# A change to a kernel

A Trainium2 kernel in raw Bass. Each change is traced through the code before it is run; then its result is given, and at the end why.

## The kernel

This version passes the check below. Parts that the changes do not touch are left out, as marked.

~~~python
from contextlib import ExitStack
import concourse.bass as bass
from concourse import mybir
ALU = mybir.AluOpType
# ... lines 5 to 11 stand in the diff
DH = 64
TOPK = 2
class Group:
    def __init__(self, reg, off=0):
        self.reg, self.off = reg, off
    def __add__(self, n):
        return Group(self.reg, self.off + n)
    def count(self, per, k):
        fixed = self.off * per + k
        return fixed if self.reg is None else self.reg * per + fixed
    def index(self):
        return self.count(1, 0)
def wait(eng, sem, g, per, k):
    v = g.count(per, k)
    if not isinstance(v, int) or v > 0:
        eng.wait_ge(sem, v)
def wait_apart(eng, sem, g, per, k, passed):
    wait(eng, sem, g, per, k)
    eng.sem_inc(passed, 1)
def audio_tower_kernel(nc, x, gamma, beta, tok_w, tok_b, w_qkv, w_out, b_out, sh_gate, sh_up, sh_down,
                       rt_gate, rt_up, rt_down, router_w, routing_bias, out):
    B, N, D = x.shape
    KEEP = int(N * 0.7)
    GB = 4
    NG = B // GB
    TOK = GB * KEEP
    NT = 3
    TT = TOK // NT
    D1 = 128
    D2 = D - D1
    INNER = HEADS * DH
    E = rt_gate.shape[0]
    NE = E + 1
    I = sh_gate.shape[1]
    IC = I // 128
    HC = NE * IC
    QK = 2 * INNER // 128
    OC = INNER // 128
    HU = 4
    UNITS = GB * HEADS // HU
# ... lines 52 to 62 stand in the diff
             if b * KEEP < (t + 1) * TT and (b + 1) * KEEP > t * TT]
    NP = len(PAIRS)
    with ExitStack() as ctx:
        def sb(name, shape, dt=F32):
            return ctx.enter_context(nc.sbuf_tensor(name, shape, dt))
        def sem(name):
            return ctx.enter_context(nc.semaphore(name))
        w_hi = sb("w_hi", [128, 2, WC], F32R)
        w_lo = sb("w_lo", [128, 2, WC], F32R)
        w_down = sb("w_down", [128, NE, IC, D])
        w_o = sb("w_o", [128, OC, D])
        w_router = sb("w_router", [128, E, D])
        ident = sb("ident", [128, 128])
# ... lines 76 to 83 stand in the diff
        neg_half = sb("neg_half", [128, GB])
        eps = sb("eps", [128, GB])
        xt = sb("xt", [N, GB, D])
        xc = sb("xc", [N, GB, D])
        bst = sb("bst", [N, GB, 6])
        mv = sb("mv", [N, GB, 2])
        rstd = sb("rstd", [N, GB])
        neg_mean = sb("neg_mean", [N, GB])
# ... lines 92 to 98 stand in the diff
        acc = sb("acc", [TT, NT, D])
        xn = sb("xn", [TT, NT, D])
        xs = sb("xs", [TT, NT, 3 * 128], F32R)
# ... lines 102 to 104 left out
        xT = sb("xT", [128, 3, TOK], F32R)
        yT = sb("yT", [128, 3, TOK], F32R)
        qk = sb("qk", [128, QK, TOK])
        oT = qk[:, 0:OC, :]
        v1 = sb("v1", [KEEP, GB, HEADS, VW])
        def pairs_of(u):
            return [divmod(HU * (u // 2) + i, PH) for i in range(HU)]
        p = sb("p", [KEEP, 2, HU, KEEP])
# ... lines 113 to 123 stand in the diff
        pr = sb("pr", [TT, NT, E])
        cmp = sb("cmp", [TT, NT, 6])
        keep = sb("keep", [TT, NT, E])
        den = sb("den", [TT, NT, 2])
        rden = sb("rden", [TT, NT])
        cw = sb("cw", [TT, NT, E])
        ps = ctx.enter_context(nc.psum_tensor("ps", [128, 8, 512], F32))
        GU0 = 4
# ... lines 132 to 144 stand in the diff
            return ps[0:parts, k, 0:cols]
        DVE_OUT = [n for n in range(NPR) if n % 4 == 3]
        ACT_OUT = [n for n in range(NPR) if n % 4 != 3]
        def copied(eng, g, n):
            d, a = sum(m <= n for m in DVE_OUT), sum(m <= n for m in ACT_OUT)
            wait(eng, S["prj_a"], g, len(ACT_OUT), a)
            wait(eng, S["prj_d"], g, len(DVE_OUT), d)
        TERMS = [("lo", 0, 0), ("hi", 0, 2), ("lo", 1, 1), ("hi", 1, 1), ("hi", 0, 0)]
        half = {"hi": w_hi, "lo": w_lo}
        CS = 4 * NT
        block = ctx.enter_context(nc.Block())
# ... lines 156 to 162 stand in the diff
                sp.dma_start(xt[:, :, :], src.rearrange("b n d -> n b d")).then_inc(S["ld_x"], 16)
            def load_piece(k):
                if k >= 2:
                    if k - 2 < NPQ:
                        sp.wait_ge(S["w_los_d"], k - 1)
# ... lines 168 to 174 stand in the diff
                    parts = [(gt, 0, I), (up, I, 2 * I)]
                for w, a, b in parts:
                    sp.dma_start(stage[:, k % 2, 0, a:b], w[0:D1, :]).then_inc(S[f"ld_w{k % 2}"], 16)
# ... lines 178 to 197 stand in the diff
                load_piece(k)
            sp.dma_start(w_o[:, :, :], w_out.rearrange("(c p) d -> p c d", p=128)).then_inc(S["ld_small"], 16)
            sp.dma_start(w_down[:, 0, :, :], sh_down.rearrange("(c p) d -> p c d", p=128)).then_inc(S["ld_small"], 16)
# ... lines 201 to 216 stand in the diff
            step(Group(None, NG - 2), True, True, False)
            step(Group(None, NG - 1), True, False, False)
            store(Group(None, NG - 1))
            sp.wait_ge(S["st_out"], 16 * NG)
        @block.tensor
        def _(pe):
            mm = nc.tensor.matmul
            def rank_rows(g):
                wait(pe, S["f_score"], g, 1, 1)
                wait(pe, S["xev_d"], g + -1, 1, 1)
                for b in range(GB):
# ... lines 228 to 247 stand in the diff
                        last = mm(ps[:, banks[k], t * TT:(t + 1) * TT], xs[:, t, 128 * k:128 * (k + 1)].bitcast(F32),
                                  ident[0:TT, 0:TT], start=True, stop=True, is_transpose=True)
                    last.then_inc(done, 1)
# ... lines 251 to 257 stand in the diff
                wait(pe, S["xev_d"], g, 1, 1)
                for n in range(NPR):
                    bk = GU0 + n % 4
                    if n < 4:
                        wait(pe, S["comb"], g + -2, CS, CS)
                    else:
                        m = n - 4
                        if m in DVE_OUT:
# ... lines 266 to 297 stand in the diff
                    wait(pe, S["ssub"], g, UNITS, u - 1)
                r = DH * (u % 2)
                for i, (b, c) in enumerate(pairs_of(u)):
                    last = mm(ps[0:KEEP, u % 2, i * KEEP:(i + 1) * KEEP], qk[r:r + DH, c, KEEP * b:KEEP * (b + 1)],
                              qk[r:r + DH, QK // 2 + c, KEEP * b:KEEP * (b + 1)], start=True, stop=True)
                last.then_inc(S["s_pe"], 1)
            def transpose_p(g, u):
                wait(pe, S["sexp"], g, UNITS, u + 1)
                if u > 0:
                    wait(pe, S["pte"], g, UNITS, u)
                for k in range(HU):
                    last = mm(ps[0:KEEP, 2, k * KEEP:(k + 1) * KEEP], p[:, u % 2, k, :], ident[0:KEEP, 0:KEEP],
                              start=True, stop=True, is_transpose=True)
                last.then_inc(S["t_pe"], 1)
# ... lines 312 to 320 stand in the diff
                    last = mm(ps[0:KEEP, 3, i * VW:(i + 1) * VW], pT[:, u % 2, i, :], v1[:, b, 2 * c + u % 2, :],
                              start=True, stop=True)
                last.then_inc(S["pv_pe"], 1)
            def gate_up(g, c, projected):
                if c == 0:
                    wait(pe, S["yev_a"], g, 2, 2)
                    wait(pe, S["yev_d"], g, 1, 1)
                    if g.reg is None and g.off == 0:
                        pe.wait_ge(S["w_his"], NPW)
# ... lines 330 to 337 left out
                for up in range(2):
                    dst = bank(GU0 + 2 * (c % 2) + up, 128, TOK)
                    c0 = 3 * INNER + e * 2 * I + up * I + 128 * ic
                    for k, (hl, wc, xk) in enumerate(TERMS):
                        last = mm(dst, half[hl][:, wc, c0:c0 + 128], yT[:, xk, :], start=(k == 0), stop=(k == 4))
                    last.then_inc(S["up_pe" if up else "gate_pe"], 1)
            def down(g, n):
                t, pair = divmod(n, 2)
                if n == 0:
                    wait(pe, S["hts"], g, HC, HC)
                    if g.reg is None and g.off == 0:
                        pe.wait_ge(S["ld_small"], 16 * (1 + NE))
                if n >= 4:
                    wait(pe, S["comb"], g, CS, 2 * (n - 3))
                for e in range(2):
                    for c in range(IC):
                        ex = 2 * pair + e
                        last = mm(ps[0:TT, GU0 + n % 4, D * e:D * (e + 1)], hT[:, ex * IC + c, TT * t:TT * (t + 1)],
                                  w_down[:, ex, c, :], start=(c == 0), stop=(c == IC - 1))
                last.then_inc(S["dn_pe"], 1)
            def out_to_features(g, c):
# ... lines 359 to 363 left out
                for b in range(GB):
                    last = mm(ps[:, c % 2, KEEP * b:KEEP * (b + 1)], o[:, b * PH + c, :],
                              ident[0:KEEP, 0:KEEP], start=True, stop=True, is_transpose=True)
                last.then_inc(S["ot_pe"], 1)
            def project_out(g, nxt):
# ... lines 369 to 374 left out
                for t in range(NT):
                    dst = ps[0:TT, 1, t * D:(t + 1) * D] if t < NT - 1 else ps[0:TT, 2, 0:D]
                    for c in range(OC):
                        last = mm(dst, oT[:, c, TT * t:TT * (t + 1)], w_o[:, c, :], start=(c == 0), stop=(c == OC - 1))
                    if t >= NT - 2:
                        last.then_inc(S["wo_pe"], 1)
            def experts_to_features(g):
                wait(pe, S["y_hi"], g, 1, 1)
                wait(pe, S["y_lo"], g, 1, 1)
                to_features((2, 0, 1), S["yt_pe"])
            def step(g, ffn, nxt, nxt2, attn=True):
# ... lines 386 to 410 stand in the diff
                    project_out(g, nxt)
                if nxt:
                    project(g + 1, g + 2 if nxt2 else None, g)
                elif attn:
                    experts_to_features(g)
# ... lines 416 to 422 stand in the diff
            with pe.Fori(1, NG - 2) as i:
                step(Group(i), True, True, True)
            step(Group(None, NG - 2), True, True, False)
            step(Group(None, NG - 1), True, False, False)
            step(Group(None, NG), True, False, False, attn=False)
        @block.scalar
        def _(act):
            af = nc.scalar.activation
# ... lines 431 to 443 stand in the diff
                af(xs[:, :, 0:D], xn[:, :, :], ACT.Copy).then_inc(S["x_hi"], 1)
            def high_part_experts(g, nxt):
                wait(act, S["y_norm"], g, 1, 1)
                if nxt:
                    wait(act, S["xt_pe"], g + 1, 3, 3)
                af(xs[:, :, 0:D], xn[:, :, :], ACT.Copy).then_inc(S["y_hi"], 1)
            def centre(g):
                wait(act, S["f_negmu"], g, 1, 1)
                wait(act, S["f_dot"], g, GB, 0)
                for b in range(GB):
                    af(xc[:, b, :], xt[:, b, :], ACT.Identity, bias=neg_mean[:, b:b + 1]).then_inc(S["f_xc"], 1)
            def features(dst, k, bk, src, g, done):
                wait(act, src, g, 3, k + 1)
# ... lines 457 to 468 stand in the diff
                af(v, v, ACT.Exp, scale=SCALE).then_inc(S["sexp"], 1)
            def copy_pT(g, u):
                wait(act, S["t_pe"], g, UNITS, u + 1)
                if u >= 2:
                    wait(act, S["pv_pe"], g, UNITS, u - 1)
                af(pT[:, u % 2, :, :], bank(2, KEEP, HU * KEEP).rearrange("q (a n) -> q a n", a=HU),
                   ACT.Copy).then_inc(S["pte"], 1)
# ... lines 476 to 480 left out
            def out_features(g, c):
                wait(act, S["ot_pe"], g, OC, c + 1)
                af(oT[:, c, :], bank(c % 2, 128, TOK), ACT.Copy).then_inc(S["oev_a"], 1)
            def router_exp(g):
                wait(act, S["rz"], g, 1, 1)
                af(ez[:, :, :], z[:, :, :], ACT.Exp, scale=-1.0).then_inc(S["rexp"], 1)
            def step(g, ffn, nxt, nxt2, attn=True):
                for s in range(UNITS + 1):
                    if ffn and s >= 1:
                        tanh_gate(g + -1, s - 1)
                    if attn and s < UNITS:
# ... lines 492 to 499 stand in the diff
                if nxt:
# ... lines 501 to 523 stand in the diff
            first = Group(None)
            split_weights(0)
# ... lines 526 to 540 stand in the diff
            step(Group(None, NG - 2), True, True, False)
            step(Group(None, NG - 1), True, False, False)
            step(Group(None, NG), True, False, False, attn=False)
        @block.vector
        def _(dve):
# ... lines 546 to 553 stand in the diff
                    v.bn_stats(bst[:, b, :], xt[:, b, :]).then_inc(S["f_bn"], 1)
                wait(dve, S["f_bn"], g, GB, GB)
                wait_apart(dve, S["f_eps"], g, 1, 0, S["passed_d"])
# ... lines 557 to 571 left out
            def rank(g, b):
# ... lines 573 to 576 left out
                v.tensor_scalar(junk[:, 0, :], row, s, None, ALU.is_gt, ALU.add,
                                accum_out=rk[:, 0, b:b + 1]).then_inc(S["f_rank"], 1)
                wait(dve, S["f_rank"], g, 2 * GB, 2 * b)
                v.scalar_tensor_tensor(out=junk[:, 1, :], in0=row, scalar=s, in1=earlier[:, :], op0=ALU.is_equal,
                                       op1=ALU.mult, accum_out=rk[:, 1, b:b + 1]).then_inc(S["f_rank"], 1)
            def masks(g):
                wait(dve, S["f_rank"], g, 2 * GB, 2 * GB)
                v.tensor_tensor(rk[:, 2, :], rk[:, 0, :], rk[:, 1, :], ALU.add).then_inc(S["f_rk"], 1)
                wait(dve, S["f_rk"], g, 3, 1)
                v.tensor_scalar(rk[:, 3, :], rk[:, 2, :], float(KEEP), 4096.0, ALU.is_ge, ALU.mult).then_inc(S["f_rk"], 1)
# ... lines 587 to 598 stand in the diff
                wait_apart(dve, S[k + "_bn"], g, NT, NT, S["passed_d"])
                for t in range(NT):
                    v.bn_aggr(lmv[:, t, :], lst[:, t, :]).then_inc(S[k + "_aggr"], 1)
            def normalise(src, g, k, other, split):
# ... lines 603 to 605 left out
                for t in range(NT):
                    last = v.tensor_scalar(xn[:, t, :], src[:, t, :], lmv[:, t, 0:1], lrs[:, t:t + 1],
                                           ALU.subtract, ALU.mult)
                last.then_inc(S[k + "_norm"], 1)
            def features(dst, bk, src, g, done):
                wait(dve, src, g, 3, 2)
# ... lines 612 to 623 stand in the diff
                                AX_X, ALU.max).then_inc(S["smax"], 1)
            def shift_scores(g, u):
                wait(dve, S["smax"], g, UNITS, u + 1)
                if u >= 2:
                    wait(dve, S["t_pe"], g, UNITS, u - 1)
                v.tensor_tensor(p[:, u % 2, :, :], bank(u % 2, KEEP, HU * KEEP).rearrange("q (a m) -> q a m", a=HU),
                                mx[:, u % 2, :].unsqueeze(2).to_broadcast([KEEP, HU, KEEP]),
                                ALU.subtract).then_inc(S["ssub"], 1)
            def row_sums(g, u):
                wait(dve, S["pv_pe"], g, UNITS, u + 1)
                s = bank(3, KEEP, HU * VW).rearrange("q (a d) -> q a d", a=HU)
                v.reciprocal(rsum[:, u % 2, :], s[:, :, DH]).then_inc(S["orec"], 1)
            def normalise_out(g, u):
# ... lines 637 to 643 stand in the diff
                                ALU.mult).then_inc(S["onm"], 1)
            def gated(g, c):
# ... lines 646 to 655 left out
            def out_features(g, c):
                wait(dve, S["ot_pe"], g, OC, c + 1)
                v.tensor_copy(oT[:, c, :], bank(c % 2, 128, TOK)).then_inc(S["oev_d"], 1)
            def combine(g, n):
                t, pair = divmod(n, 2)
                if n == 0:
                    wait(dve, S["cws"], g, 1, 1)
                    wait(dve, S["st_out"], g, 16, 0)
                wait(dve, S["dn_pe"], g, 2 * NT, n + 1)
                bk = ps[0:TT, GU0 + n % 4, :]
                a = acc[:, t, :]
                def mine(k):
                    wait(dve, S["comb"], g, CS, 4 * t + k)
                if pair == 0:
                    v.tensor_tensor(a, bk[:, 0:D], h2[:, t, :], ALU.add).then_inc(S["comb"], 1)
                    mine(1)
                    v.scalar_tensor_tensor(out=a, in0=bk[:, D:2 * D], scalar=cw[:, t, 0:1], in1=a, op0=ALU.mult,
                                           op1=ALU.add).then_inc(S["comb"], 1)
                else:
                    mine(2)
                    v.scalar_tensor_tensor(out=a, in0=bk[:, 0:D], scalar=cw[:, t, 1:2], in1=a, op0=ALU.mult,
                                           op1=ALU.add).then_inc(S["comb"], 1)
                    mine(3)
                    v.scalar_tensor_tensor(out=a, in0=bk[:, D:2 * D], scalar=cw[:, t, 2:3], in1=a, op0=ALU.mult,
                                           op1=ALU.add).then_inc(S["comb"], 1)
# ... lines 681 to 709 left out
            def step(g, ffn, nxt, nxt2, attn=True):
                for s in range(UNITS + 1):
# ... lines 712 to 724 left out
                    if attn and s < UNITS:
                        row_max(g, s)
                    if ffn and s >= 2:
# ... lines 728 to 733 stand in the diff
                    gated(g + -1, HC - 1)
                if attn:
                    normalise_out(g, UNITS - 2)
                if ffn:
                    hidden(g + -1, HC - 1)
                if attn:
                    row_sums(g, UNITS - 1)
                    normalise_out(g, UNITS - 1)
# ... lines 742 to 748 stand in the diff
                if ffn:
                    combine(g + -1, 1)
                if nxt:
                    normalise(h, g + 1, "x", "y", g + -1)
                if ffn:
                    combine(g + -1, 2)
                if attn:
# ... lines 756 to 771 stand in the diff
                    residual(g)
                    ln_stats(h2, g, "y")
                if nxt:
                    projected(g + 1, 3)
# ... lines 776 to 793 left out
                if nxt:
                    projected(g + 1, 15)
                if attn:
# ... lines 797 to 804 stand in the diff
                                   op1=ALU.add, accum_out=score0[:, 0:1]).then_inc(S["c_bw"], 1)
            dve.wait_ge(S["c_bw"], 1)
            v.tensor_tensor(score0[:, 0:1], score0[:, 0:1], score0[:, 1:2], ALU.add).then_inc(S["c_s0"], 1)
            first = Group(None)
            dve.wait_ge(S["ld_bias"], 48)
# ... lines 810 to 814 left out
            dve.wait_ge(S["c_s0"], 1)
            score_stats(first)
# ... lines 817 to 829 stand in the diff
            features(xT, 3, S["xt_pe"], first, S["xev_d"])
            score_dots(first + 1)
            for n in DVE_OUT:
# ... lines 833 to 844 left out
        def _(pool):
            q = nc.gpsimd
            q.memset(ident[:, :], 0.0).then_inc(S["c_ident"], 1)
            q.memset(earlier[:, :], 1.0).then_inc(S["c_mask"], 1)
# ... lines 849 to 851 left out
            q.affine_select(out=ident[:, :], in_=ident[:, :], compare_op=ALU.not_equal, fill=1.0, base=0,
                            pattern=[[-1, 128]], channel_multiplier=1).then_inc(S["c_ident"], 1)
            pool.wait_ge(S["c_mask"], 1)
            q.affine_select(out=earlier[:, :], in_=earlier[:, :], compare_op=ALU.is_gt, fill=0.0, base=0,
                            pattern=[[-1, N]], channel_multiplier=1).then_inc(S["c_mask"], 1)
# ... lines 857 to 864 stand in the diff
                wait(pool, S["f_scale"], g, 1, 0)
                q.tensor_tensor(rstd[:, :], mv[:, :, 1], eps[0:N, 0:GB], ALU.add).then_inc(S["f_eps"], 1)
                wait(pool, S["f_eps"], g, 1, 1)
                q.tensor_tensor(rstd[:, :], rstd[:, :], neg_half[0:N, 0:GB], ALU.pow).then_inc(S["f_rstd"], 1)
            def ln_rstd(g, k):
                wait(pool, S[k + "_aggr"], g, NT, NT)
                q.tensor_tensor(lrs[:, :], lmv[:, :, 1], eps[0:TT, 0:NT], ALU.add).then_inc(S[k + "_eps"], 1)
                wait(pool, S[k + "_eps"], g, 1, 1)
                q.tensor_tensor(lrs[:, :], lrs[:, :], neg_half[0:TT, 0:NT], ALU.pow).then_inc(S[k + "_rstd"], 1)
            def low_part(g, k):
                wait(pool, S[k + "_hi"], g, 1, 1)
# ... lines 876 to 883 stand in the diff
            def router_pick(g):
                wait(pool, S["rprob"], g, 1, 1)
                wait(pool, S["comb"], g, CS, 0)
# ... lines 887 to 889 left out
                q.tensor_tensor(cmp[:, :, 2], p1, p2, ALU.subtract).then_inc(S["rcmp"], 1)
                wait_apart(pool, S["rcmp"], g, 4, 1, S["passed_p"])
# ... lines 892 to 903 left out
                q.tensor_tensor(den[:, :, 0], keep[:, :, 0], keep[:, :, 1], ALU.add).then_inc(S["rkeep"], 1)
                wait(pool, S["rkeep"], g, 4, 3)
                q.tensor_tensor(den[:, :, 1], den[:, :, 0], keep[:, :, 2], ALU.add).then_inc(S["rkeep"], 1)
                wait(pool, S["rden_s"], g, 1, 1)
                q.tensor_tensor(cw[:, :, :], keep[:, :, :], rden[:, :].unsqueeze(2).to_broadcast([TT, NT, E]),
# ... lines 909 to 922 stand in the diff
                    ln_rstd(g, "y")
                if nxt:
                    residual_bias(g + 1)
                if attn:
                    low_part(g, "y")
# ... lines 928 to 939 stand in the diff
            step(Group(None, NG - 2), True, True, False)
            step(Group(None, NG - 1), True, False, False)
            step(Group(None, NG), True, False, False, attn=False)
# ... lines 943 to 963 left out
~~~

## The check

Each version is built for the chip and then run in the instruction-level simulator with its race detector on. The run must end, and the outputs must be finite and agree with the reference within bounds. A version can fail by a data race, a semaphore race, a deadlock, NaN or inf, wrong values, a read of memory that it has not written, or a refusal by the build. The simulator fills memory that was never written with NaN and refuses most reads of bytes that still belong to an earlier tile.

## Change 1, to the kernel above

~~~diff
--- before.py
+++ after.py
@@ -5,7 +5,9 @@
 ACT = mybir.ActivationFunctionType
 F32 = mybir.dt.float32
 F32R = mybir.dt.float32r
+F16 = mybir.dt.float16
 I16 = mybir.dt.int16
+U32 = mybir.dt.uint32
 AX_X = mybir.AxisListType.X
 LN_EPS = 1e-5
 HEADS = 12
@@ -52,11 +54,13 @@
     PH = HEADS // 2
     VH = INNER // 2
     VW = DH + 1
-    NPR = QK + 2 * GB
+    NV = 2 * NT
+    NPR = NV + QK
     WC = 3 * INNER + NE * 2 * I
     PIECE = 768
     NPQ = 3 * INNER // PIECE
     NPW = WC // PIECE
+    PIECES = [2, 0, 1] + list(range(NPQ, NPW))
     SCALE = DH ** -0.5
     assert TOK % NT == 0 and TOK <= 512 and NE * IC == UNITS and 2 * I == PIECE and E == 3 and TOPK == 2
     PAIRS = [(b, t) for b in range(GB) for t in range(NT)
@@ -76,8 +80,7 @@
         earlier = sb("earlier", [N, N])
         place = sb("place", [N, NP, TT], I16)
         gw = sb("gw", [128, D])
-        brow = sb("brow", [128, D])
-        wrow = sb("wrow", [128, D])
+        token = sb("token", [N, GB], F16)
         bias_o = sb("bias_o", [128, D])
         bias_r = sb("bias_r", [128, E])
         score0 = sb("score0", [128, 2])
@@ -92,7 +95,9 @@
         score = sb("score", [N, 3, GB])
         junk = sb("junk", [N, 2, N])
         rk = sb("rk", [N, 4, GB])
-        mask = sb("mask", [N, NP, TT])
+        row0 = sb("row0", [TT, NT])
+        idx = sb("idx", [TT, NT], U32)
+        mask = sb("mask", [N, NP, TT], F16)
         h = sb("h", [TT, NT, D])
         hb = sb("hb", [TT, NT, D])
         h2 = sb("h2", [TT, NT, D])
@@ -113,11 +118,16 @@
         pT = sb("pT", [KEEP, 2, HU, KEEP])
         mx = sb("mx", [KEEP, 2, HU])
         rsum = sb("rsum", [KEEP, 2, HU])
-        o = sb("o", [KEEP, GB * PH, 2 * DH])
+        o_v = sb("o_v", [128, GB * PH * 2 * DH])
+        o = o_v[0:KEEP, :].rearrange("q (n d) -> q n d", d=2 * DH)
+        vt = o_v[0:TT, 0:NT * HEADS * VW].rearrange("q (t n) -> q t n", t=NT)
+        vth = o_v[0:TT, 0:NT * HEADS * VW].rearrange("q (t a d) -> q t a d", t=NT, a=HEADS)
         hT = sb("hT", [128, HC, TOK])
         th = sb("th", [128, 2, TOK])
         stage = hT[:, :, :].rearrange("p c n -> p (c n)")[:, 0:4 * PIECE].rearrange(
             "p (r a n) -> p r a n", r=2, a=2)
+        spare = hT[:, :, :].rearrange("p c n -> p (c n)")[:, 4 * PIECE:4 * PIECE + 2 * D]
+        wrow, brow = spare[:, 0:D], spare[:, D:2 * D]
         z = sb("z", [TT, NT, E])
         rjunk = sb("rjunk", [TT, E, D])
         ez = sb("ez", [TT, NT, E])
@@ -132,13 +142,13 @@
         names = """ld_const ld_bias ld_w0 ld_w1 ld_x st_out ld_small
             c_ident c_mask c_ones c_neg c_gw c_bw c_s0 c_rw w_his w_los_d w_los_p
             f_bn f_aggr f_negmu f_eps f_rstd f_xc f_dot f_scale f_score f_bc f_rank f_rk f_mask
-            sel hev hbs
+            f_sel f_row f_idx ld_h ld_v v_ones hbs
             x_bn x_aggr x_eps x_rstd x_norm x_hi x_lo
             y_bn y_aggr y_eps y_rstd y_norm y_hi y_lo
             xt_pe xev_a xev_d prj prj_a prj_d
             s_pe smax ssub sexp t_pe pte pv_pe orec onm ot_pe oev_a oev_d wo_pe h2s
             yt_pe yev_a yev_d gate_pe up_pe tanhs silus hts dn_pe comb
-            passed_d passed_p
+            passed_d passed_p passed_s
             rdot rz rexp rone rprob rcmp rkeep rden_s cws""".split()
         S = {n: sem("s_" + n) for n in names}
         def bank(k, parts, cols):
@@ -156,7 +166,7 @@
         @block.sync
         def _(sp):
             def bcast(dst, src, done):
-                sp.dma_start(dst[:, :], src.partition_broadcast(128)).then_inc(S[done], 16)
+                sp.dma_start(dst, src.partition_broadcast(128)).then_inc(S[done], 16)
             def load_x(g):
                 v = g.index()
                 src = x[v * GB:v * GB + GB] if isinstance(v, int) else x[bass.ds(v * GB, GB), :, :]
@@ -168,7 +178,8 @@
                     else:
                         sp.wait_ge(S["w_los_p"], k - 1 - NPQ)
                 if k < NPQ:
-                    parts = [(w_qkv[:, PIECE * k:PIECE * (k + 1)], 0, PIECE)]
+                    c = PIECES[k]
+                    parts = [(w_qkv[:, PIECE * c:PIECE * (c + 1)], 0, PIECE)]
                 else:
                     e = k - NPQ
                     gt, up = (sh_gate, sh_up) if e == 0 else (rt_gate[e - 1], rt_up[e - 1])
@@ -178,20 +189,20 @@
                     sp.dma_start(stage[0:D2, k % 2, 1, a:b], w[D1:D, :]).then_inc(S[f"ld_w{k % 2}"], 16)
                     sp.dma_start(stage[D2:2 * D2, k % 2, 1, a:b], w[D1:D, :]).then_inc(S[f"ld_w{k % 2}"], 16)
             def store(g):
-                sp.wait_ge(S["comb"], g.count(CS, CS))
+                wait_apart(sp, S["comb"], g, CS, CS, S["passed_s"])
                 v = g.index()
                 flat = out.rearrange("b k d -> (b k) d")
                 dst = flat[v * TOK:(v + 1) * TOK] if isinstance(v, int) else flat[bass.ds(v * TOK, TOK), :]
                 sp.dma_start(dst.rearrange("(t q) d -> q t d", t=NT), acc[:, :, :]).then_inc(S["st_out"], 16)
             load_x(Group(None))
-            bcast(gw, gamma, "ld_const")
+            bcast(gw[:, :], gamma, "ld_const")
             bcast(wrow, tok_w, "ld_const")
             bcast(brow, beta, "ld_const")
             sp.dma_start(score0[:, 1:2], tok_b.partition_broadcast(128)).then_inc(S["ld_const"], 16)
             load_piece(0)
             load_piece(1)
-            bcast(bias_o, b_out, "ld_bias")
-            bcast(bias_r, routing_bias, "ld_bias")
+            bcast(bias_o[:, :], b_out, "ld_bias")
+            bcast(bias_r[:, :], routing_bias, "ld_bias")
             sp.dma_start(rjunk[:, :, :].rearrange("q e d -> q (e d)"),
                          router_w.rearrange("d e -> (d e)").partition_broadcast(TT)).then_inc(S["ld_bias"], 16)
             for k in range(2, NPQ):
@@ -201,16 +212,27 @@
             for e in range(E):
                 sp.dma_start(w_down[:, e + 1, :, :],
                              rt_down[e].rearrange("(c p) d -> p c d", p=128)).then_inc(S["ld_small"], 16)
-            sp.wait_ge(S["sel"], 2)
+            sp.wait_ge(S["f_dot"], GB)
             load_x(Group(None, 1))
             for k in range(NPQ, NPW):
                 load_piece(k)
+            def align_v(g):
+                wait_apart(sp, S["v_ones"], g, 1, 1, S["passed_s"])
+                wait_apart(sp, S["prj_a"], g, len(ACT_OUT), sum(n < NV for n in ACT_OUT), S["passed_s"])
+                wait_apart(sp, S["prj_d"], g, len(DVE_OUT), sum(n < NV for n in DVE_OUT), S["passed_s"])
+                for b, t in PAIRS:
+                    lo, hi = max(b * KEEP, t * TT), min((b + 1) * KEEP, (t + 1) * TT)
+                    sp.dma_start(v1[lo - b * KEEP:hi - b * KEEP, b, :, :].rearrange("q a d -> q (a d)"),
+                                 vt[lo - t * TT:hi - t * TT, t, :]).then_inc(S["ld_v"], 16)
             def step(g, ffn, nxt, nxt2):
                 if nxt2:
-                    wait(sp, S["sel"], g + 1, 2, 2)
+                    wait_apart(sp, S["f_dot"], g + 1, GB, GB, S["passed_s"])
                     load_x(g + 2)
                 if ffn:
                     store(g + -1)
+                if nxt:
+                    align_v(g + 1)
+            align_v(Group(None))
             step(Group(None), False, True, True)
             with sp.Fori(1, NG - 2) as i:
                 step(Group(i), True, True, True)
@@ -228,20 +250,14 @@
                     last = mm(ps[0:N, 3, b * N:(b + 1) * N], score[:, 2, b:b + 1].to_broadcast([N, N]),
                               ident[0:N, 0:N], start=True, stop=True, is_transpose=True)
                 last.then_inc(S["f_bc"], 1)
-            def select(g, tiles):
-                if 0 in tiles:
-                    wait(pe, S["f_mask"], g, GB, GB)
-                    wait(pe, S["ld_x"], g, 16, 16)
-                    wait(pe, S["pte"], g, UNITS, 0)
-                for t in tiles:
-                    if t == NT - 1:
-                        wait(pe, S["onm"], g, UNITS, 0)
+            def select(g):
+                wait(pe, S["f_mask"], g, GB, GB)
+                for t in range(NT):
                     mine = [n for n, (b, u) in enumerate(PAIRS) if u == t]
-                    dst = ps[0:TT, 2, t * D:(t + 1) * D] if t < NT - 1 else ps[0:TT, 3, 0:D]
                     for n in mine:
-                        last = mm(dst, mask[:, n, :], xt[:, PAIRS[n][0], :], start=(n == mine[0]), stop=(n == mine[-1]))
-                    if t >= NT - 2:
-                        last.then_inc(S["sel"], 1)
+                        last = mm(ps[0:TT, 3, 4 * t:4 * t + 1], mask[:, n, :], token[:, PAIRS[n][0]:PAIRS[n][0] + 1],
+                                  start=(n == mine[0]), stop=(n == mine[-1]))
+                last.then_inc(S["f_sel"], 1)
             def to_features(banks, done):
                 for k in range(3):
                     for t in range(NT):
@@ -251,7 +267,10 @@
             def tokens_to_features(g):
                 wait(pe, S["x_hi"], g, 1, 1)
                 wait(pe, S["x_lo"], g, 1, 1)
+                wait(pe, S["pte"], g, UNITS, 0)
+                wait(pe, S["onm"], g, UNITS, 0)
                 wait(pe, S["oev_a"], g, OC // 2, 0)
+                wait(pe, S["f_idx"], g, 1, 1)
                 to_features((2, 3, 0), S["xt_pe"])
             def project(g, rows, experts):
                 wait(pe, S["xev_a"], g, 2, 2)
@@ -266,32 +285,32 @@
                             wait(pe, S["prj_d"], g, len(DVE_OUT), DVE_OUT.index(m) + 1)
                         else:
                             wait(pe, S["prj_a"], g, len(ACT_OUT), ACT_OUT.index(m) + 1)
-                    if g.reg is None and g.off == 0:
-                        k = min(n * 128 // PIECE, NPQ - 1)
-                        if n in (0, PIECE // 128, QK):
-                            pe.wait_ge(S["w_his"], k + 1)
-                            pe.wait_ge(S["w_los_d"], k + 1)
-                    if n < QK:
+                    if g.reg is None and g.off == 0 and (n == 0 or n >= NV and (n - NV) % (PIECE // 128) == 0):
+                        k = 1 if n == 0 else 2 + (n - NV) // (PIECE // 128)
+                        pe.wait_ge(S["w_his"], k)
+                        pe.wait_ge(S["w_los_d"], k)
+                    if n >= NV:
+                        c = n - NV
                         dst = bank(bk, 128, TOK)
                     else:
-                        b, f = divmod(n - QK, 2)
-                        dst = bank(bk, KEEP, VH)
+                        t, f = divmod(n, 2)
+                        dst = bank(bk, TT, VH)
                     for k, (hl, wc, xk) in enumerate(TERMS):
                         w = half[hl]
-                        if n < QK:
-                            last = mm(dst, w[:, wc, 128 * n:128 * (n + 1)], xT[:, xk, :], start=(k == 0), stop=(k == 4))
+                        if n >= NV:
+                            last = mm(dst, w[:, wc, 128 * c:128 * (c + 1)], xT[:, xk, :], start=(k == 0), stop=(k == 4))
                         else:
                             c0 = 2 * INNER + VH * f
-                            last = mm(dst, xT[:, xk, KEEP * b:KEEP * (b + 1)], w[:, wc, c0:c0 + VH],
+                            last = mm(dst, xT[:, xk, TT * t:TT * (t + 1)], w[:, wc, c0:c0 + VH],
                                       start=(k == 0), stop=(k == 4))
                     last.then_inc(S["prj"], 1)
-                    if n == 6 and rows is not None:
+                    if n == 5 and rows is not None:
                         rank_rows(rows)
-                    if n == 15 and experts is not None:
+                    if n == 13 and experts is not None:
                         experts_to_features(experts)
             def scores(g, u):
                 if u == 0:
-                    copied(pe, g, QK - 1)
+                    copied(pe, g, NPR - 1)
                     wait(pe, S["yev_d"], g + -1, 1, 1)
                     wait(pe, S["yev_a"], g + -1, 2, 2)
                 if u >= 2:
@@ -312,9 +331,9 @@
             def weigh_v(g, u, ranked=False):
                 wait(pe, S["pte"], g, UNITS, u + 1)
                 if u == 0:
-                    copied(pe, g, NPR - 1)
+                    wait(pe, S["ld_v"], g, 16 * NP, 16 * NP)
                 if u == 0 and ranked:
-                    wait(pe, S["f_rank"], g + 1, 2 * GB, 2 * GB)
+                    wait(pe, S["f_idx"], g + 1, 1, 1)
                 if u > 0:
                     wait(pe, S["onm"], g, UNITS, u)
                 for i, (b, c) in enumerate(pairs_of(u)):
@@ -386,25 +405,25 @@
                 for s in range(UNITS + 1):
                     if attn and s < UNITS:
                         scores(g, s)
+                    if nxt and s == 0:
+                        select(g + 1)
                     if ffn and s >= 1:
                         gate_up(g + -1, s - 1, attn)
                     if attn and s >= 1:
                         transpose_p(g, s - 1)
                     if attn and s >= 2:
                         weigh_v(g, s - 2, nxt)
-                if nxt:
-                    select(g + 1, range(NT - 1))
+                if ffn:
+                    down(g + -1, 0)
                 if attn:
                     weigh_v(g, UNITS - 1)
                 if ffn:
-                    down(g + -1, 0)
-                if nxt:
-                    select(g + 1, [NT - 1])
+                    down(g + -1, 1)
                 for c in range(OC):
                     if attn:
                         out_to_features(g, c)
-                    if ffn and c + 1 < 2 * NT:
-                        down(g + -1, c + 1)
+                    if ffn and c + 2 < 2 * NT:
+                        down(g + -1, c + 2)
                 if nxt:
                     tokens_to_features(g + 1)
                 if attn:
@@ -416,7 +435,7 @@
             pe.wait_ge(S["c_ident"], 2)
             first = Group(None)
             rank_rows(first)
-            select(first, range(NT))
+            select(first)
             tokens_to_features(first)
             project(first, first + 1, None)
             step(first, False, True, True)
@@ -431,13 +450,8 @@
             def split_weights(k):
                 loads = sum(3 if m < NPQ else 6 for m in range(k % 2, k + 1, 2))
                 act.wait_ge(S[f"ld_w{k % 2}"], 16 * loads)
-                af(w_hi[:, :, PIECE * k:PIECE * (k + 1)], stage[:, k % 2, :, :], ACT.Copy).then_inc(S["w_his"], 1)
-            def copy_selected(g):
-                wait(act, S["sel"], g, 2, 1)
-                wait(act, S["hbs"], g, 1, 0)
-                af(h[:, 0:2, :], ps[0:TT, 2, 0:2 * D].rearrange("q (t d) -> q t d", t=2), ACT.Copy).then_inc(S["hev"], 1)
-                wait(act, S["sel"], g, 2, 2)
-                af(h[:, 2, :], ps[0:TT, 3, 0:D], ACT.Copy).then_inc(S["hev"], 1)
+                c = PIECES[k]
+                af(w_hi[:, :, PIECE * c:PIECE * (c + 1)], stage[:, k % 2, :, :], ACT.Copy).then_inc(S["w_his"], 1)
             def high_part_tokens(g):
                 wait(act, S["x_norm"], g, 1, 1)
                 wait(act, S["yt_pe"], g + -1, 3, 0)
@@ -457,12 +471,12 @@
                 af(dst[:, k, :], bank(bk, 128, TOK), ACT.Copy).then_inc(done, 1)
             def projected(g, n):
                 wait(act, S["prj"], g, NPR, n + 1)
-                if n < QK:
-                    af(qk[:, n, :], bank(GU0 + n % 4, 128, TOK), ACT.Copy).then_inc(S["prj_a"], 1)
+                if n >= NV:
+                    af(qk[:, n - NV, :], bank(GU0 + n % 4, 128, TOK), ACT.Copy).then_inc(S["prj_a"], 1)
                 else:
-                    b, f = divmod(n - QK, 2)
-                    af(v1[:, b, f * 6:f * 6 + 6, 0:DH],
-                       bank(GU0 + n % 4, KEEP, VH).rearrange("q (a d) -> q a d", d=DH), ACT.Copy).then_inc(S["prj_a"], 1)
+                    t, f = divmod(n, 2)
+                    af(vth[:, t, f * 6:f * 6 + 6, 0:DH],
+                       bank(GU0 + n % 4, TT, VH).rearrange("q (a d) -> q a d", d=DH), ACT.Copy).then_inc(S["prj_a"], 1)
             def exponentials(g, u):
                 wait(act, S["ssub"], g, UNITS, u + 1)
                 v = p[:, u % 2, :, :]
@@ -492,8 +506,8 @@
                         exponentials(g, s)
                     if attn and s >= 1:
                         copy_pT(g, s - 1)
-                if nxt:
-                    copy_selected(g + 1)
+                    if not ffn and s % 3 == 1 and s < UNITS:
+                        split_weights(NPQ + s // 3)
                 if attn:
                     out_features(g, 0)
                     out_features(g, 2)
@@ -501,23 +515,24 @@
                     high_part_tokens(g + 1)
                 if attn:
                     out_features(g, 4)
+                if nxt:
+                    features(xT, 0, 2, S["xt_pe"], g + 1, S["xev_a"])
+                    features(xT, 2, 0, S["xt_pe"], g + 1, S["xev_a"])
                 if nxt2:
                     centre(g + 2)
                 if nxt:
-                    features(xT, 0, 2, S["xt_pe"], g + 1, S["xev_a"])
-                    features(xT, 2, 0, S["xt_pe"], g + 1, S["xev_a"])
                     for n in ACT_OUT[0:5]:
                         projected(g + 1, n)
                 if attn:
                     high_part_experts(g, nxt)
                 if nxt:
-                    for n in ACT_OUT[5:12]:
+                    for n in ACT_OUT[5:11]:
                         projected(g + 1, n)
                 if attn:
                     features(yT, 0, 2, S["yt_pe"], g, S["yev_a"])
                     features(yT, 2, 1, S["yt_pe"], g, S["yev_a"])
                 if nxt:
-                    for n in ACT_OUT[12:]:
+                    for n in ACT_OUT[11:]:
                         projected(g + 1, n)
                 if attn:
                     router_exp(g)
@@ -526,15 +541,12 @@
             centre(first)
             for k in range(1, NPQ):
                 split_weights(k)
-            copy_selected(first)
             high_part_tokens(first)
             centre(first + 1)
             features(xT, 0, 2, S["xt_pe"], first, S["xev_a"])
             features(xT, 2, 0, S["xt_pe"], first, S["xev_a"])
             for n in ACT_OUT:
                 projected(first, n)
-            for k in range(NPQ, NPW):
-                split_weights(k)
             step(first, False, True, True)
             with act.Fori(1, NG - 2) as i:
                 step(Group(i), True, True, True)
@@ -546,8 +558,9 @@
             v = nc.vector
             def split_low(k):
                 dve.wait_ge(S["w_his"], k + 1)
-                v.tensor_tensor(w_lo[:, :, PIECE * k:PIECE * (k + 1)], stage[:, k % 2, :, :],
-                                w_hi[:, :, PIECE * k:PIECE * (k + 1)].bitcast(F32), ALU.subtract).then_inc(S["w_los_d"], 1)
+                c = PIECES[k]
+                v.tensor_tensor(w_lo[:, :, PIECE * c:PIECE * (c + 1)], stage[:, k % 2, :, :],
+                                w_hi[:, :, PIECE * c:PIECE * (c + 1)].bitcast(F32), ALU.subtract).then_inc(S["w_los_d"], 1)
             def score_stats(g):
                 wait(dve, S["ld_x"], g, 16, 16)
                 for b in range(GB):
@@ -587,12 +600,20 @@
                 wait(dve, S["f_rk"], g, 3, 2)
                 v.tensor_tensor(rk[:, 3, :], rk[:, 3, :], rk[:, 2, :], ALU.add).then_inc(S["f_rk"], 1)
                 wait(dve, S["f_rk"], g, 3, 3)
-                wait(dve, S["sel"], g, 2, 0)
+                wait(dve, S["f_sel"], g, 1, 0)
                 for b in range(GB):
                     mine = [n for n, (c, t) in enumerate(PAIRS) if c == b]
                     a, z_ = mine[0], mine[-1] + 1
                     v.tensor_scalar(mask[:, a:z_, :], place[:, a:z_, :], rk[:, 3, b:b + 1], None,
                                     ALU.is_equal).then_inc(S["f_mask"], 1)
+            def kept_numbers(g):
+                wait(dve, S["f_sel"], g, 1, 1)
+                wait(dve, S["f_row"], g, 1, 1)
+                wait(dve, S["ld_h"], g, 16 * NT, 0)
+                v.tensor_tensor(idx[:, :], ps[0:TT, 3, 0:4 * NT].rearrange("q (t c) -> q t c", c=4)[:, :, 0], row0[:, :],
+                                ALU.add).then_inc(S["f_idx"], 1)
+                wait(dve, S["f_idx"], g, 1, 1)
+                v.tensor_scalar(row0[:, :], row0[:, :], float(GB * N), None, ALU.add).then_inc(S["f_row"], 1)
             def ln_stats(src, g, k):
                 for t in range(NT):
                     v.bn_stats(lst[:, t, :], src[:, t, :]).then_inc(S[k + "_bn"], 1)
@@ -612,12 +633,12 @@
                 v.tensor_copy(dst[:, 1, :], bank(bk, 128, TOK)).then_inc(done, 1)
             def projected(g, n):
                 wait(dve, S["prj"], g, NPR, n + 1)
-                if n < QK:
-                    v.tensor_copy(qk[:, n, :], bank(GU0 + n % 4, 128, TOK)).then_inc(S["prj_d"], 1)
+                if n >= NV:
+                    v.tensor_copy(qk[:, n - NV, :], bank(GU0 + n % 4, 128, TOK)).then_inc(S["prj_d"], 1)
                 else:
-                    b, f = divmod(n - QK, 2)
-                    v.tensor_copy(v1[:, b, f * 6:f * 6 + 6, 0:DH],
-                                  bank(GU0 + n % 4, KEEP, VH).rearrange("q (a d) -> q a d", d=DH)).then_inc(S["prj_d"], 1)
+                    t, f = divmod(n, 2)
+                    v.tensor_copy(vth[:, t, f * 6:f * 6 + 6, 0:DH],
+                                  bank(GU0 + n % 4, TT, VH).rearrange("q (a d) -> q a d", d=DH)).then_inc(S["prj_d"], 1)
             def row_max(g, u):
                 wait(dve, S["s_pe"], g, UNITS, u + 1)
                 v.tensor_reduce(mx[:, u % 2, :], bank(u % 2, KEEP, HU * KEEP).rearrange("q (a m) -> q a m", a=HU),
@@ -637,7 +658,7 @@
                 s = bank(3, KEEP, HU * VW).rearrange("q (a d) -> q a d", a=HU)
                 wait(dve, S["orec"], g, UNITS, u + 1)
                 if u == 0:
-                    wait(dve, S["ot_pe"], g, OC, 0)
+                    wait(dve, S["ld_v"], g, 16 * NP, 16 * NP)
                 k = HU * (u // 2)
                 v.tensor_tensor(o[:, k:k + HU, DH * (u % 2):DH * (u % 2 + 1)], s[:, :, 0:DH],
                                 rsum[:, u % 2, :].unsqueeze(2).to_broadcast([KEEP, HU, DH]),
@@ -728,6 +749,8 @@
                         hidden(g + -1, s - 2)
                     if attn and s < UNITS:
                         shift_scores(g, s)
+                    if nxt and s == 0:
+                        kept_numbers(g + 1)
                 if attn:
                     row_sums(g, UNITS - 2)
                 if ffn:
@@ -742,7 +765,7 @@
                 if ffn:
                     combine(g + -1, 0)
                 if nxt:
-                    wait(dve, S["hev"], g + 1, 2, 2)
+                    wait(dve, S["ld_h"], g + 1, 16 * NT, 16 * NT)
                     ln_stats(h, g + 1, "x")
                 if attn:
                     out_features(g, 1)
@@ -756,16 +779,16 @@
                     out_features(g, 3)
                 if ffn:
                     combine(g + -1, 3)
-                if ffn:
-                    combine(g + -1, 4)
-                if attn:
-                    out_features(g, 5)
                 if nxt2:
                     score_stats(g + 2)
                 if ffn:
+                    combine(g + -1, 4)
+                if attn:
+                    out_features(g, 5)
+                if nxt:
+                    features(xT, 3, S["xt_pe"], g + 1, S["xev_d"])
+                if ffn:
                     combine(g + -1, 5)
-                if nxt:
-                    features(xT, 3, S["xt_pe"], g + 1, S["xev_d"])
                 if nxt2:
                     score_dots(g + 2)
                 if attn:
@@ -797,8 +820,6 @@
                     features(yT, 0, S["yt_pe"], g, S["yev_d"])
                 if nxt2:
                     masks(g + 2)
-                if nxt:
-                    projected(g + 1, 19)
             dve.wait_ge(S["ld_const"], 16 * 4)
             v.tensor_tensor(gw[:, :], gw[:, :], wrow[:, :], ALU.mult).then_inc(S["c_gw"], 1)
             v.tensor_tensor_reduce(out=brow[:, :], in0=brow[:, :], in1=wrow[:, :], scale=1.0, scalar=0.0, op0=ALU.mult,
@@ -817,13 +838,15 @@
             split_low(0)
             score_dots(first)
             split_low(1)
-            dve.wait_ge(S["c_mask"], 2 + NP)
+            dve.wait_ge(S["c_mask"], 2 + NP + 1)
             for b in range(GB):
                 rank(first, b)
             masks(first)
+            v.memset(row0[:, :], 0.0).then_inc(S["f_row"], 1)
+            kept_numbers(first)
             for k in range(2, NPQ):
                 split_low(k)
-            dve.wait_ge(S["hev"], 2)
+            dve.wait_ge(S["ld_h"], 16 * NT)
             ln_stats(h, first, "x")
             normalise(h, first, "x", "y", first + -1)
             score_stats(first + 1)
@@ -857,8 +880,8 @@
             for n, (b, t) in enumerate(PAIRS):
                 q.iota(place[:, n, :], pattern=[[1, TT]], base=TT * t - KEEP * b,
                        channel_multiplier=0).then_inc(S["c_mask"], 1)
-            for b in range(GB):
-                q.memset(v1[:, b, :, DH], 1.0).then_inc(S["c_ones"], 1)
+            q.iota(token[:, :], pattern=[[N, GB]], base=0, channel_multiplier=1,
+                   allow_small_or_imprecise_dtypes=True).then_inc(S["c_mask"], 1)
             pool.wait_ge(S["c_neg"], 2)
             def score_rstd(g):
                 wait(pool, S["f_aggr"], g, GB, GB)
@@ -876,8 +899,18 @@
                 q.tensor_tensor(xs[:, :, D:D + D2], xn[:, :, D1:D], xs[:, :, D1:D].bitcast(F32), ALU.subtract)
                 q.tensor_tensor(xs[:, :, 2 * 128:3 * 128], xn[:, :, 0:D1], xs[:, :, 0:D1].bitcast(F32),
                                 ALU.subtract).then_inc(S[k + "_lo"], 1)
+            def gather(g):
+                wait(pool, S["f_idx"], g, 1, 1)
+                wait(pool, S["hbs"], g, 1, 0)
+                wait_apart(pool, S["x_norm"], g, 1, 0, S["passed_p"])
+                for t in range(NT):
+                    pool.indirect_dma_start(h[:, t, :], None, x.rearrange("b n d -> (b n) d"),
+                                            bass.IndirectOffsetOnAxis(ap=idx[:, t:t + 1], axis=0)).then_inc(S["ld_h"], 16)
+            def ones_of_v(g):
+                wait_apart(pool, S["ot_pe"], g, OC, 0, S["passed_p"])
+                q.memset(vth[:, :, :, DH], 1.0).then_inc(S["v_ones"], 1)
             def residual_bias(g):
-                wait(pool, S["hev"], g, 2, 2)
+                wait(pool, S["ld_h"], g, 16 * NT, 16 * NT)
                 wait(pool, S["h2s"], g, 2, 0)
                 q.tensor_tensor(hb[:, :, :], h[:, :, :], bias_o[0:TT, :].unsqueeze(1).to_broadcast([TT, NT, D]),
                                 ALU.add).then_inc(S["hbs"], 1)
@@ -909,14 +942,21 @@
                                 ALU.mult).then_inc(S["cws"], 1)
             def split_low(k):
                 pool.wait_ge(S["w_his"], k + 1)
-                q.tensor_tensor(w_lo[:, :, PIECE * k:PIECE * (k + 1)], stage[:, k % 2, :, :],
-                                w_hi[:, :, PIECE * k:PIECE * (k + 1)].bitcast(F32), ALU.subtract).then_inc(S["w_los_p"], 1)
+                c = PIECES[k]
+                q.tensor_tensor(w_lo[:, :, PIECE * c:PIECE * (c + 1)], stage[:, k % 2, :, :],
+                                w_hi[:, :, PIECE * c:PIECE * (c + 1)].bitcast(F32), ALU.subtract).then_inc(S["w_los_p"], 1)
             def step(g, ffn, nxt, nxt2, attn=True):
+                if nxt:
+                    gather(g + 1)
                 if ffn:
                     router_pick(g + -1)
+                else:
+                    for k in range(NPQ, NPW):
+                        split_low(k)
                 if nxt:
                     ln_rstd(g + 1, "x")
                     low_part(g + 1, "x")
+                    ones_of_v(g + 1)
                 if nxt2:
                     score_rstd(g + 2)
                 if attn:
@@ -928,12 +968,12 @@
             first = Group(None)
             score_rstd(first)
             pool.wait_ge(S["ld_bias"], 48)
+            gather(first)
+            ones_of_v(first)
             ln_rstd(first, "x")
             low_part(first, "x")
             score_rstd(first + 1)
             residual_bias(first)
-            for k in range(NPQ, NPW):
-                split_low(k)
             step(first, False, True, True)
             with pool.Fori(1, NG - 2) as i:
                 step(Group(i), True, True, True)
~~~

### Trace

1. The diff, hunk by hunk.
- Dtypes F16 and U32 are added. NV = 2*NT = 6, NPR goes from 20 to 18, and PIECES = [2, 0, 1, 3, 4, 5, 6].
- `brow`/`wrow` move into `spare` inside hT. `token`, `row0` and `idx` are new, and `mask` becomes F16.
- `o` becomes a view of `o_v`, shared with `vt`/`vth`.
- Semaphores: `sel` and `hev` go; f_sel, f_row, f_idx, ld_h, ld_v, v_ones and passed_s come.
- SP: loads follow PIECES, load_x waits f_dot, and `align_v` copies vt to v1 by DMA.
- PE: select writes row numbers to bank 3 columns 0, 4, 8. V is projected first, in TT-row tiles. weigh_v waits ld_v and f_idx. down moves.
- ACT: copy_selected goes, and split_weights(3..6) moves inside the first step. centre moves.
- DVE: `kept_numbers` is new, V goes to vth, normalise_out waits ld_v, and the order of combine changes.
- Pool: token iota, `gather`, `ones_of_v`; the v1 memset goes; split_low(3..6) moves into the first step.

2. Constants. INNER = 768 and UNITS = 4*12/4 = 12. PIECE = 768 gives NPQ = 2304/768 = 3. The assert `2 * I == PIECE` gives I = 384, and E = 3 gives NE = 4. WC = 2304 + 4*768 = 5376, so NPW = 7. GB = 4 and NT = 3, so TT = 4*KEEP/3. PAIRS is (0,0), (1,0), (1,1), (2,1), (2,2), (3,2), so NP = 6.

3. Memory views. `vt` needs 3*12*65 = 2340 elements per partition and `o_v` has 4*6*128 = 3072, so it fits. `spare` ends at element 3072 + 2*D. With D = 192 (`D2:2 * D2` fits 128 partitions, and a bank holds two tiles of D) that is 3456, against 12*TOK in hT. The value of N is not printed, so the sum cannot be finished. The builder's slice needs TOK of at least 288; nothing printed contradicts it.

4. Does the token number survive F16? token[n, b] = N*b + n is at most 4*128 - 1 = 511, an integer F16 holds exactly. Each mask column is one-hot across the pairs of a tile, and the PE sums in fp32. `idx` then adds row0, which grows by GB*N a group. The wait is `c_mask, 2 + NP + 1` = 9: memset, affine_select, six iotas and token. The count closes.

5. Is bank 3 safe for select? select(g+1) follows scores(g,0) and waits `S["f_mask"], g, GB, GB`. DVE reaches masks only after `f_rank` 2*GB, so the reads of the rank rows are finished. The next writer, weigh_v(g,0), waits `f_idx` of g+1, which fires after DVE has read the columns. The three start flags clear bits bank-wide, but each group ends before the next begins, and by the Trainium skill's page on PSUM a clear leaves data alone. Closed.

6. Is gather ordered? It waits f_idx(g), hbs for the previous group's read of h, and x_norm for the previous normalise. It adds 3*16 = 48 to ld_h. Readers wait the full 48*(g+1), and kept_numbers waits 48*g before it rewrites idx. Three DMAs share the semaphore, but only the total is used, so the partial-count hazard in the Trainium skill's DMA page does not arise.

7. Projection order. n = 0..5 are V and need piece 0, whose column block is PIECES[0] = 2, starting at 1536 = 2*INNER. The wait there is k = 1. At n = 6 it is k = 2 (columns 0..767), and at n = 12 it is k = 3. These match the new order.

8. The moved weight splits. ACT, inside step: `if not ffn and s % 3 == 1 and s < UNITS: split_weights(NPQ + s // 3)`. In the first step this gives s = 1: piece 3, s = 4: piece 4, s = 7: piece 5, s = 10: piece 6. Pool runs `for k in range(NPQ, NPW): split_low(k)` after gather(1). split_low(k) waits `S["w_his"], k + 1`, so split_low(3) needs 4 and split_low(4) needs 5. The fifth increment of w_his is split_weights(4), at s = 4.

9. SP order. After load_x(1) it runs `for k in range(NPQ, NPW): load_piece(k)`, and only then `align_v(Group(None))`. The waits are:
- k = 3: w_los_d >= 2.
- k = 4: w_los_d >= 3.
- k = 5: `wait_ge(S["w_los_p"], k - 1 - NPQ)` = 1.
- k = 6: w_los_p >= 2.
The DVE prologue supplies 3 on w_los_d. w_los_p >= 2 needs split_low(4), hence ACT at s = 4.

10. Can ACT reach s = 4 before align_v(0) runs? PE in step(first):
- s = 0: scores 0, select(1).
- s = 1: scores 1, transpose_p 0.
- s = 2: scores 2, transpose_p 1, weigh_v(0,0).
weigh_v(0,0) now has `wait(pe, S["ld_v"], g, 16 * NP, 16 * NP)`, so it waits ld_v >= 96. The only increments of ld_v are the six DMAs in align_v. PE therefore stops before scores 3.
ACT runs exponentials 0, 1 and 2, copy_pT 0 and 1, and split_weights(3) at s = 1. At s = 3, exponentials(0,3) waits ssub >= 4. DVE shift_scores(3) waits smax >= 4, and row_max(3) waits `s_pe` >= 4, which is scores 3. ACT stops at s = 3, with w_his = 4.

11. Is there a way round the cycle? Pool's gather(1) gets f_idx(1) from DVE at s = 0, so Pool passes it. split_low(3) brings w_los_p to 1, which frees load_piece(5). split_low(4) stops at w_his >= 5, and SP stops in load_piece(6) at w_los_p >= 2. The printed code increments w_los_p only in Pool's split_low, and ld_v only in align_v. The SP queue is one instruction stream, so align_v(0) cannot overtake the stopped wait. The cycle is: SP (w_los_p 2), Pool (w_his 5), ACT (ssub 4), DVE (s_pe 4), PE (ld_v 96), back to SP. No timing alters it.

12. Did the old order have it? ACT ran all splits before step(first), and Pool did the same with split_low. v1 was filled by ACT and DVE, not by SP. Both halves of the cycle are new.

13. Remaining places. The v1 ones memset and its c_ones increments are gone. No printed line waits on c_ones, and lines left out cannot be judged. align_v copies the ones column from vt after v_ones. o overwrites vt only after ld_v 96, by `if u == 0: wait(dve, S["ld_v"], ...)`. ones_of_v for the next group waits `ot_pe`, so the reads of o are over. No race closer to the start shows in the prologue.

14. Weighing. The five-engine cycle of steps 9 to 11 is met in the first step, on every schedule, before any output is stored. Steps 3 to 7 and 13 found nothing earlier; the open points there (N, hidden lines) are only possible faults. The expected result is a stop with SP in load_piece(6) and PE in weigh_v(0,0).

Verdict before the run: it deadlocks (chance of passing: 3 in 100).

### Result

The version deadlocked.

~~~text
DeadlockException: Deadlock detected!
simulate(): machine quiescent with 14 timeline(s) still parked — deadlock:
  Core 0: ACT waits for DVE, DVE waits for PE, PE waits for SP, SP waits for PL, PL waits for ACT.
  The program has branches, so an instruction said to be still to come may never run.
  Core 0: ACT is stuck at I-2697 (Activation, kernel.py:483): s_ssub (Sem160) is 3 and must be >= 4. DVE I-3541 (TensorTensor, kernel.py:650) would add 1, but comes 5 instructions after I-3533, where DVE is stuck; 44 more instructions would add to it.
  Core 0: DVE is stuck at I-
~~~

## Trying a fix

Steps 9 to 11 found this cycle. The message's ACT stop, `s_ssub` 3 needing 4, is step 10's `exponentials(0,3)`, and SP waits for PL at `w_los_p`; the rest is cut. A repair must issue `align_v(Group(None))` before `load_piece(6)`, but after `load_x(Group(None, 1))`.

~~~diff
--- before.py
+++ after.py
@@ -215,6 +215,4 @@
             sp.wait_ge(S["f_dot"], GB)
             load_x(Group(None, 1))
-            for k in range(NPQ, NPW):
-                load_piece(k)
             def align_v(g):
                 wait_apart(sp, S["v_ones"], g, 1, 1, S["passed_s"])
@@ -234,4 +232,6 @@
                     align_v(g + 1)
             align_v(Group(None))
+            for k in range(NPQ, NPW):
+                load_piece(k)
             step(Group(None), False, True, True)
             with sp.Fori(1, NG - 2) as i:
~~~

`align_v(Group(None))` needs only `v_ones` and the first six projections, which use pieces 0 to 2, so it no longer depends on the later splits. With `ld_v` at 96, PE passes `weigh_v(0,0)`, ACT reaches s = 4, and pieces 5 and 6 follow. The first load of x stays ahead, as DVE and ACT need it. No count or space changes. The left-out lines and races in later groups, hidden by the early stop, remain the main risk. Chance of passing: 80 in 100.

The patched version passed the check.

The pass confirms that the cycle is gone; the patched version was not run on a chip. The patch cures the fault, with more order than needed: pieces 3 to 5 now also load behind `align_v(Group(None))`. Three details of the text before that run are wrong. The first six projections use piece 0 alone ("n == 0" waits for k = 1). The printed part of the message says that SP waits for PL but names no semaphore; `w_los_p` comes from the trace. And "must" is too strong: putting the splits of pieces 3 to 6 back ahead of the first step would also open the cycle.

## Why change 1 failed

The deciding rule is in the code: each engine's stream is in order and the waits close a circle. Before the change, ACT, DVE and Pool finished the splits of every piece ahead of the first step, so the waits of `load_piece` needed nothing from that step; and ACT and DVE copied V into `v1`, so `weigh_v` needed no DMA from the SP queue. The Trainium skill's hang page names unsatisfiable semaphore waits as a cause of kernel hangs, so a chip would hang too (not run).

The trace in hindsight. Steps 9 to 11 decided it: the `w_los_p` >= 2 wait, the `ld_v` >= 96 wait, and the absence of any way round. Recounted, thresholds 2, 3, 1, 2 for k = 3 to 6, `w_his` = 4 and `ssub` = 3 all hold. One detail of steps 10 and 11 does not hold: where DVE stands.

Step 3 rested on N and D, whose values are not printed. Steps 10 and 11 placed DVE at `row_max(3)`, on `s_pe` >= 4. The message puts the fourth `ssub` increment five instructions after the place where DVE is stuck, and from the `s_pe` wait of `row_max(3)` the printed code has at most four. DVE therefore stands earlier, in the left-out lines of the loop, likely in `row_sums(0,0)` on `pv_pe`, which `weigh_v(0,0)` raises. DVE waits for PE either way, so the cycle and the verdict stand. The pass of the patched version settles, for the simulator, the doubts of steps 3 and 13 about the size of hT and the dropped `c_ones` increments, since the patch leaves both alone.

To carry over. When a DMA is added to an in-order queue, or the work that its earlier waits rest on moves later, follow each wait ahead of that DMA in the same queue back to its producer, and check that the producer does not need the DMA's own semaphore, directly or through other engines.
